# A change to a kernel

A Trainium2 kernel in raw Bass. Each change is traced through the code before it is run; then its result is given, and at the end why.

## The kernel

This version passes the check below. Lines that stand in the diff are not repeated here, as marked.

~~~python
from contextlib import ExitStack
import concourse.bass as bass
from concourse import mybir
ALU = mybir.AluOpType
ACT = mybir.ActivationFunctionType
AX = mybir.AxisListType
F32 = mybir.dt.float32
I32 = mybir.dt.int32
U32 = mybir.dt.uint32
FR = mybir.dt.float32r
P = 128
BATCH, FIELDS, EMBED, MAPS = 512, 64, 16, 128
HID1, HID2 = 512, 256
BB = P
NBB = BATCH // BB
COLS = 512
CB = COLS // EMBED
PER = BB // CB
NCB = BATCH // CB
HT, FT = 16, 8
NI0, NI1, NJ = FIELDS // HT, MAPS // HT, FIELDS // FT
GROUP = 4
RING = 3
X1_RING = 4
W2_PIECE, W2_RING = 4, 4
# ... lines 26 to 33 stand in the diff
             [(1, 2), (1, 4), (1, 6), (2, 7)], [(1, 5), (1, 7), (2, 4), (2, 6)],
             [(PAIR, 0), (PAIR, 2)]]
L1_SPLIT = [2, 1, 2, 1, 0]
L1_PRODUCTS = [[(0, 0, 0, 2, 4)], [(0, 0, 3, 2, 3), (3, 3, 6, 1, 1)], [(0, 1, 2, 2, 3), (3, 2, 7, 1, 1)],
               [(0, 1, 5, 2, 2), (2, 2, 4, 2, 2)], []]
# ... lines 39 to 47 stand in the diff
SB = sum(n > 0 for n in L1_SPLIT)
NS = 2 * NA + SB
assert NG * PER % RING == 0 and NI1 == 2 * X1_RING and SB % 2 == 0 and NA % 2 == 0 and NP % W2_RING == 0
def tiles_of(groups, split, whole):
    return [tile for group, n in zip(groups, split) for tile in (group[:len(group) - n] if whole else group[len(group) - n:])]
L1_WHOLE, L1_PARTS = (tiles_of(L1_GROUPS, L1_SPLIT, whole) for whole in (True, False))
L2_WHOLE, L2_PARTS = (tiles_of(L2_GROUPS[0] + L2_GROUPS[1], L2_SPLIT * 2, whole) for whole in (True, False))
# ... lines 55 to 83 stand in the diff
        def ps(name, shape):
            return ctx.enter_context(nc.psum_tensor(name, shape, F32))
        def sem(name):
            return ctx.enter_context(nc.semaphore(name))
        w0 = sb("w0", [P, len(L1_WHOLE), P])
        w1 = sb("w1", [P, len(L2_WHOLE), P])
        w_high = sb("w_high", [P, NPARTS, P], FR)
        w_low = sb("w_low", [P, NPARTS, P], FR)
        w2 = sb("w2", [P, W2_RING, W2_PIECE, P])
        wt3 = sb("wt3", [P, HID2 // P])
        cin_bias = sb("cin_bias", [P, 3])
        bias3_sum = sb("bias3_sum", [P, 1])
        bt1 = sb("bt1", [P, HID1 // P])
# ... lines 97 to 105 stand in the diff
        x1h = sb("x1h", [P, X1_RING, COLS])
        prod = sb("prod", [P, RING, GROUP, COLS])
        high = sb("high", [P, PARTS, COLS], FR)
        low = sb("low", [P, PARTS, COLS], FR)
        x2 = sb("x2", [P, COLS])
        x2t = sb("x2t", [P, NCH, MAPS])
        x0d = sb("x0d", [P, 2, NCH, 2, FIELDS])
        gram = sb("gram", [P, FIELDS, BB])
        sums = sb("sums", [P, 3, BATCH])
        staged = gram[:, :, :].rearrange("p f b -> p (f b)")
        parts_raw = staged[:, 0:NPARTS * P].rearrange("p (n o) -> p n o", o=P)
        n_second = len(L1_WHOLE) + len(L1_PARTS) - 2
        w0_second = staged[:, NPARTS * P:(NPARTS + n_second) * P].rearrange("p (n o) -> p n o", o=P)
        wt1 = x0f[:, 1, 0:4, :]
        wt2 = x0f[:, 1, 4:6, :].rearrange("p a n -> p (a n)").rearrange("p (k n) -> p k n", n=HID2)
        dense = x0f[0:EMBED, 1, 6, :]
# ... lines 122 to 138 stand in the diff
        x1_ready, x2_ready = sem("x1_ready"), sem("x2_ready")
        sum1_done, sum2_done = sem("sum1_done"), sem("sum2_done")
        sum3_done = sem("sum3_done")
        gram_ps_done, gram_copied = sem("gram_ps_done"), sem("gram_copied")
        w2_in = [sem(f"w2_in{r}") for r in range(W2_RING)]
        w2_used = sem("w2_used")
        mlp_ps_done, mlp_ready = sem("mlp_ps_done"), sem("mlp_ready")
        out_written = sem("out_written")
        def walk(eng, step):
            step(0, 0, 0)
            with eng.Fori(0, NBB - 1) as t:
                for k in range(1, PER + 1):
                    step(t, k, t * PER + k)
            for k in range(1, PER):
                step(NBB - 1, k, PER * (NBB - 1) + k)
        def is_last(c):
            return isinstance(c, int) and c == NCB - 1
# ... lines 156 to 181 stand in the diff
            sp.dma_start(w0_second, ins["w0_second"]).then_inc(w0_in, 16)
            sp.dma_start(cin_bias[:, :], ins["cin_bias"]).then_inc(bias_in, 16)
# ... lines 184 to 209 stand in the diff
            for i in range(X1_RING):
# ... lines 211 to 235 stand in the diff
                        load_w2((n + W2_RING) % NP)
            walk(sp, step)
            sp.wait_ge(prod_ready, groups_before(NCB) - NB)
            sp.dma_start(wt1[:, 0:3, :], ins["wt1"][0:3 * P, :].rearrange("(k p) n -> p k n", p=P)).then_inc(mlp_in, 16)
            sp.dma_start(wt1[0:EMBED, 3, :], ins["wt1"][3 * P:3 * P + EMBED, :]).then_inc(mlp_in, 16)
            sp.dma_start(wt2, ins["wt2"].rearrange("(k p) n -> p k n", p=P)).then_inc(mlp_in, 16)
            sp.dma_start(dense, ins["dense"]).then_inc(mlp_in, 16)
            sp.dma_start(wt3[:, :], ins["wt3"]).then_inc(mlp_in, 16)
            sp.dma_start(bt1[:, :], ins["bt1"]).then_inc(mlp_in, 16)
            sp.dma_start(bt2[:, :], ins["bt2"]).then_inc(mlp_in, 16)
            for n in range(NP - W2_RING):
                sp.wait_ge(w2_used, (NBB - 1) * NP + n + 1)
                load_w2(n + W2_RING)
            sp.wait_ge(mlp_ready, 7)
            sp.dma_start(out.rearrange("b a -> a b"), y[0:1, :]).then_inc(out_written, 16)
# ... lines 251 to 256 stand in the diff
                for at, (i, j) in enumerate(tiles):
                    if i == PAIR:
                        continue
                    rows = slice(HALF if j == 2 * i else 0, P)
                    nc.vector.tensor_tensor(home[rows, at, :], home[rows, at, :], w0_second[rows, n, :],
                                            ALU.add).then_inc(w0_folded, 1)
                    n += 1
            for s, (a, b) in enumerate(((0, len(L1_PARTS)), (len(L1_PARTS), NPARTS))):
                dve.wait_ge(w_high_ready, s + 1)
                nc.vector.tensor_tensor(w_low[:, a:b, :], parts_raw[:, a:b, :], w_high[:, a:b, :].bitcast(F32),
                                        ALU.subtract).then_inc(w_low_ready, 1)
# ... lines 268 to 278 stand in the diff
                else:
                    i, j = GROUPS[place][x][0]
# ... lines 281 to 296 stand in the diff
                        [P, NCH, 2, FIELDS]),
                    pair_mask[:, :].unsqueeze(1).unsqueeze(3).to_broadcast([P, NCH, 2, FIELDS]),
                    ALU.mult).then_inc(bank_copied, 1)
# ... lines 300 to 318 stand in the diff
                    if place != LAYER1 and x % 2 == 0:
# ... lines 320 to 335 stand in the diff
                    earlier.append(split + (SPLIT[place][x] > 0))
                    if k and (place, x) == (FIRST, 5):
# ... lines 338 to 344 stand in the diff
            walk(dve, step)
            g_last = groups_before(NCB) - NB - 1
            low_part(SECOND, NA - 1, splits_before(NCB) - SB - 1, g_last % RING)
            dve.wait_ge(x2_ready, NCB)
            sum_dims(x2, 1, NCB - 1, sum2_done)
        @block.scalar
        def _(act):
            act.wait_ge(w0_folded, n_second)
            nc.scalar.activation(w_high[:, 0:len(L1_PARTS), :], parts_raw[:, 0:len(L1_PARTS), :],
                                 ACT.Copy).then_inc(w_high_ready, 1)
            act.wait_ge(parts_in, 16)
            nc.scalar.activation(w_high[:, len(L1_PARTS):, :], parts_raw[:, len(L1_PARTS):, :],
                                 ACT.Copy).then_inc(w_high_ready, 1)
            act.wait_ge(bias_in, 16)
            nc.scalar.mul(bias3_sum[:, :], cin_bias[:, 2:3], float(EMBED)).then_inc(sum3_done, 1)
            def high_part(place, x, g, split, buf):
                count = SPLIT[place][x]
                slots = part_slots(split, count)
                if not (isinstance(split, int) and split < 2):
                    act.wait_ge(split_used, split - 1)
                act.wait_ge(prod_ready, g + 1)
# ... lines 366 to 388 stand in the diff
                if r == 0:
                    act.wait_ge(gram_ps_done, c + 1)
                to = gram[:, :, q * CB:(q + 1) * CB].rearrange("h f (n r a) -> h r n a f", n=NCH, r=4)[:, r]
                nc.scalar.activation(to, g_ps[:, r, :].rearrange("h (n a f) -> h n a f", n=NCH, a=2),
                                     ACT.Copy).then_inc(gram_copied, 1)
            def store_sum3(t):
                act.wait_ge(sum3_done, t + 1)
# ... lines 396 to 432 stand in the diff
            act.wait_ge(mlp_in, 16 * 7)
            for m in range(HID1 // P):
                act.wait_ge(mlp_ps_done, m + 1)
                nc.scalar.activation(hid1[:, m, :], g_ps[:, m, :], ACT.Relu, bias=bt1[:, m:m + 1]).then_inc(mlp_ready, 1)
            for m in range(HID2 // P):
                act.wait_ge(mlp_ps_done, HID1 // P + m + 1)
                nc.scalar.activation(hid2[:, m, :], l2_ps[:, m, :], ACT.Relu, bias=bt2[:, m:m + 1]).then_inc(mlp_ready, 1)
            act.wait_ge(mlp_ps_done, HID1 // P + HID2 // P + 1)
            nc.scalar.activation(y[0:1, :], t_ps[0:1, :], ACT.Copy).then_inc(mlp_ready, 1)
        @block.tensor
        def _(pe):
            def wait_bank(n):
                if not (isinstance(n, int) and n == 0):
                    pe.wait_ge(bank_copied, n)
            def turn(to, rows, n):
                a, m = rows.base_partition(), rows.partition_size()
                unit = ident[a:a + m, a:a + m]
# ... lines 450 to 501 stand in the diff
                        mm = nc.tensor.matmul(g_ps[:, r, n * P:(n + 1) * P], x2t[rows, n, :],
                                              x0d[rows, b, n, :, :].rearrange("p a f -> p (a f)"), start=True, stop=True)
                mm.then_inc(gram_ps_done, 1)
            def layer3(t):
                for n in range(NP):
                    pe.wait_ge(w2_in[n % W2_RING], 16 * (NP // W2_RING * t + n // W2_RING + 1))
                    for e in range(W2_PIECE):
                        f = n * W2_PIECE + e
                        mm = nc.tensor.matmul(l1_ps[:, 0:BB], w2[:, n % W2_RING, e, :], gram[:, f, :],
# ... lines 511 to 529 stand in the diff
                        pe.wait_ge(x1_ready, c + 1)
# ... lines 531 to 560 stand in the diff
            pe.wait_ge(sum1_done, NCB)
            pe.wait_ge(sum2_done, NCB)
            pe.wait_ge(sum3_done, NBB + 1)
            for m in range(HID1 // P):
                for n in range(4):
                    rows = P if n < 3 else EMBED
                    rhs = sums[:, n, :] if n < 3 else dense
                    mm = nc.tensor.matmul(g_ps[:, m, :], wt1[0:rows, n, m * P:(m + 1) * P], rhs, start=n == 0, stop=n == 3)
                mm.then_inc(mlp_ps_done, 1)
            for m in range(HID2 // P):
                for n in range(HID1 // P):
                    pe.wait_ge(mlp_ready, n + 1)
                    mm = nc.tensor.matmul(l2_ps[:, m, :], wt2[:, n, m * P:(m + 1) * P], hid1[:, n, :],
                                          start=n == 0, stop=n == HID1 // P - 1)
                mm.then_inc(mlp_ps_done, 1)
            for n in range(HID2 // P):
                pe.wait_ge(mlp_ready, HID1 // P + n + 1)
                mm = nc.tensor.matmul(t_ps[0:1, :], wt3[:, n:n + 1], hid2[:, n, :], start=n == 0, stop=n == HID2 // P - 1)
            mm.then_inc(mlp_ps_done, 1)
def kernel(**inputs):
    import numpy as np
    import concourse.bacc as bacc
    from concourse.bass_utils import run_bass_kernel_spmd
    a = {name: np.asarray(value) for name, value in inputs.items()}
    w0, w1, w2 = a["L0_rec_W0"], a["L0_rec_W1"], a["L0_rec_W2"]
    w0_hf = w0.reshape(MAPS, NI0, HT, NJ, FT).transpose(1, 3, 2, 4, 0).reshape(NI0, NJ, P, MAPS)
    w0_fh = w0.reshape(MAPS, NJ, FT, NI0, HT).transpose(3, 1, 4, 2, 0).reshape(NI0, NJ, P, MAPS)
    w1_hf = w1.reshape(MAPS, NI1, HT, NJ, FT).transpose(1, 3, 2, 4, 0).reshape(NI1, NJ, P, MAPS)
    def w0_tile(i, j):
# ... lines 590 to 598 stand in the diff
        "w1_whole": np.stack([w1_hf[i, j] for i, j in L2_WHOLE], axis=1),
        "w1_parts": np.stack([w1_hf[i, j] for i, j in L2_PARTS], axis=1),
        "w2": w2.reshape(MAPS, MAPS, FIELDS).transpose(1, 2, 0),
        "cin_bias": np.stack([a["L0_rec_b0"], a["L0_rec_b1"], a["L0_rec_b2"]], axis=1),
        "wt1": a["W_top1"], "wt2": a["W_top2"],
        "wt3": a["W_top3"].reshape(HID2 // P, P).T,
        "bt1": a["b_top1"].reshape(HID1 // P, P).T,
        "bt2": a["b_top2"].reshape(HID2 // P, P).T,
# ... lines 607 to 618 stand in the diff
~~~

## The check

Each version is built for the chip and then run in the instruction-level simulator with its race detector on. The run must end, and the outputs must be finite and agree with the reference within bounds. A version can fail by a data race, a semaphore race, a deadlock, NaN or inf, wrong values, a read of memory that it has not written, or a refusal by the build. The simulator fills memory that was never written with NaN and refuses most reads of bytes that still belong to an earlier tile.

## Change 1, to the kernel above

~~~diff
--- before.py
+++ after.py
@@ -26,8 +26,8 @@
 NP = FIELDS // W2_PIECE
 NCH = COLS // P
 X0_DMAS = NJ + NI0
-DPG = 4
-NX = EMBED // DPG
+GF = P // CB
+NGA = FIELDS // GF
 HALF = P // 2
 PAIR = "pair"
 L1_GROUPS = [[(0, 0), (0, 2), (0, 4), (0, 6)], [(0, 3), (0, 5), (0, 7), (3, 6)],
@@ -39,9 +39,19 @@
 L2_GROUPS = [[[(i, j + n) for n in range(GROUP)] for i in range(s * NI1 // 2, (s + 1) * NI1 // 2)
               for j in range(0, NJ, GROUP)] for s in range(2)]
 L2_SPLIT = [2, 1] * (NI1 // 2)
-FIRST, LAYER1, SECOND = range(3)
-GROUPS = {FIRST: L2_GROUPS[0], LAYER1: L1_GROUPS, SECOND: L2_GROUPS[1]}
-SPLIT = {FIRST: L2_SPLIT, LAYER1: L1_SPLIT, SECOND: L2_SPLIT}
+QF = FIELDS // 4
+START_GROUPS = [[(0, 0)], [(0, 2), (0, 3), (1, 2), (PAIR, 0)], [(0, 5), (1, 4), (1, 5), (2, 4)],
+                [(0, 7), (1, 7), (0, 4), (0, 6)], [(PAIR, 2), (3, 6)], [(1, 6), (2, 7)], [(2, 6)]]
+START_SPLIT = [0, 0, 0, 2, 1, 2, 1]
+START_QUARTER = [0, 1, 2, 3, 3, 3, 3]
+START_PRODUCTS = [[(0, 0, 0, 1, 1)], [(0, 0, 2, 1, 2), (2, 1, 2, 1, 1)], [(0, 0, 5, 1, 1), (1, 1, 4, 1, 2), (3, 2, 4, 1, 1)],
+                  [(0, 0, 7, 1, 1), (1, 1, 7, 1, 1), (2, 0, 4, 2, 2)], [(1, 3, 6, 1, 1)],
+                  [(0, 1, 6, 1, 1), (1, 2, 7, 1, 1)], [(0, 2, 6, 1, 1)]]
+QG = NGA // 4
+FIRST, LAYER1, SECOND, START = range(4)
+GROUPS = {FIRST: L2_GROUPS[0], LAYER1: L1_GROUPS, SECOND: L2_GROUPS[1], START: START_GROUPS}
+SPLIT = {FIRST: L2_SPLIT, LAYER1: L1_SPLIT, SECOND: L2_SPLIT, START: START_SPLIT}
+PRODUCTS = {LAYER1: L1_PRODUCTS, START: START_PRODUCTS}
 PARTS = 3
 NA, NB = len(L2_GROUPS[0]), len(L1_GROUPS)
 NG = 2 * NA + NB
@@ -55,29 +65,23 @@
 NPARTS = len(L1_PARTS) + len(L2_PARTS)
 STEP = [(FIRST, x) for x in range(NA)] + [(LAYER1, x) for x in range(NB)] + [(SECOND, x) for x in range(NA)]
 LAST_STEP = [(place, x) for place, x in STEP if place != LAYER1]
+START_G = len(START_GROUPS)
+START_S = sum(n > 0 for n in START_SPLIT)
 def groups_before(c):
-    return NG * c + NB
+    return NG * c + START_G
 def splits_before(c):
-    return NS * c + SB
-def x0_copied(t):
-    return NX if isinstance(t, int) and t == 0 else 12 * t + 2
-class TransposeBank:
-    def __init__(self, t, k, c):
-        self.has_x0 = k == 2 and not isinstance(c, int)
-        if k == 0:
-            self.x2t = 12 * NBB - 1
-            self.x0d = NX + 1
-        else:
-            self.x2t = 12 * t + (0, 6, 8, 14, 16)[k] - (4 if isinstance(c, int) and k == 3 else 0)
-            self.x0d = self.x2t + 1
-        self.x0 = self.x0d + 1
+    return NS * c + START_S
+def x2_use(c):
+    return NCB * 2 - 1 if isinstance(c, int) and c == NCB - 1 else 2 * c + 2
+def x0_use(c):
+    return 0 if isinstance(c, int) and c == 0 else 2 * c - 1
 def repeat_each(rows, n):
     (step, r), (cs, cols) = rows.ap
     return bass.AP(rows.tensor, rows.offset, [[step, r], [0, n], [cs, cols]])
 def repeat_set(rows, n):
     (step, r), (cs, cols) = rows.ap
     return bass.AP(rows.tensor, rows.offset, [[0, n], [step, r], [cs, cols]])
-def dlrm_tower(nc, ins, tables, out):
+def dlrm_tower(nc, ins, out):
     with ExitStack() as ctx:
         def sb(name, shape, dt=F32):
             return ctx.enter_context(nc.sbuf_tensor(name, shape, dt))
@@ -97,9 +101,10 @@
         bt2 = sb("bt2", [P, HID2 // P])
         ident = sb("ident", [P, P])
         pair_mask = sb("pair_mask", [P, 2])
-        ids = sb("ids", [P, NBB, FIELDS], I32)
-        emb = sb("emb", [P, FIELDS, EMBED])
-        x0 = sb("x0", [P, HALF, EMBED])
+        table_rows = sb("table_rows", [P, NCB, NGA], I32)
+        first_row = sb("first_row", [P, NGA], I32)
+        emb = sb("emb", [P, 2, NGA, EMBED])
+        x0 = sb("x0", [FIELDS, COLS])
         x0f = sb("x0f", [P, 2, NJ, COLS])
         x0h = sb("x0h", [P, NI0, COLS])
         x1 = sb("x1", [P, COLS])
@@ -122,17 +127,19 @@
         hid1 = x0f[:, 0, 0:4, :]
         hid2 = x0f[:, 0, 4:6, :]
         y = x0f[:, 0, 6, :]
-        x0_dram = nc.dram_tensor("x0_dram", (NBB, FIELDS, BB * EMBED), F32, kind="Internal").ap()
+        x0_dram = nc.dram_tensor("x0_dram", (NCB, FIELDS, COLS), F32, kind="Internal").ap()
         l1_ps = ps("l1_ps", [P, COLS])
         l2_ps = ps("l2_ps", [P, 2, COLS])
         t_ps = ps("t_ps", [P, COLS])
         g_ps = ps("g_ps", [P, 4, COLS])
-        ids_in, ident_in, mask_in, bias_in = sem("ids_in"), sem("ident_in"), sem("mask_in"), sem("bias_in")
+        ids_in, rows_ready = sem("ids_in"), sem("rows_ready")
+        ident_in, mask_in, bias_in = sem("ident_in"), sem("mask_in"), sem("bias_in")
         w0_in, w1_in, parts_in, mlp_in = sem("w0_in"), sem("w1_in"), sem("parts_in"), sem("mlp_in")
         w0_folded, w_high_ready, w_low_ready = sem("w0_folded"), sem("w_high_ready"), sem("w_low_ready")
-        gathered = sem("gathered")
+        gathered = [sem(f"gathered{r}") for r in range(2)]
+        gathered0 = [sem(f"gathered0_{v}") for v in range(4)]
         bank_filled, bank_copied = sem("bank_filled"), sem("bank_copied")
-        x0_stored, x0_in = sem("x0_stored"), sem("x0_in")
+        x0_stored, x0_in, x0_rows_in = sem("x0_stored"), sem("x0_in"), sem("x0_rows_in")
         x1h_in = [sem(f"x1h_in{r}") for r in range(X1_RING)]
         prod_ready, prod_used = sem("prod_ready"), sem("prod_used")
         high_ready, low_ready, split_used = sem("high_ready"), sem("low_ready"), sem("split_used")
@@ -156,26 +163,27 @@
         def groups(k, c):
             split = 0
             for n, (place, x) in enumerate(LAST_STEP if is_last(c) else STEP):
-                yield n, place, x, (NB + NG * k + n) % RING, split
+                yield n, place, x, (START_G + NG * k + n) % RING, split
                 split += SPLIT[place][x] > 0
         def part_slots(split, count):
             return slice(0, 2) if count == 2 else slice(2, 3)
         block = ctx.enter_context(nc.Block())
         @block.gpsimd
         def _(pool):
-            pool.wait_ge(ids_in, 16)
-            for t in range(NBB):
-                if t:
-                    pool.wait_ge(bank_copied, x0_copied(t - 1))
-                for f in range(FIELDS):
-                    nc.gpsimd.indirect_dma_start(
-                        out=emb[:, f, :], out_offset=None, in_=tables[f],
-                        in_offset=bass.IndirectOffsetOnAxis(ap=ids[:, t, f:f + 1].bitcast(U32), axis=0),
-                    ).then_inc(gathered, 16)
-                pool.wait_ge(gathered, 16 * FIELDS * (t + 1))
+            def lookup(c, b, g, done):
+                nc.gpsimd.indirect_dma_start(
+                    out=emb[:, b, g, :], out_offset=None, in_=ins["table"],
+                    in_offset=bass.IndirectOffsetOnAxis(ap=table_rows[:, c, g:g + 1].bitcast(U32), axis=0)).then_inc(done, 16)
+            pool.wait_ge(rows_ready, 1)
+            for c in range(NCB):
+                if c >= 2:
+                    pool.wait_ge(x0_stored, 16 * (c + 2))
+                for g in range(NGA):
+                    lookup(c, c % 2, g, gathered[c % 2] if c else gathered0[g // QG])
         @block.sync
         def _(sp):
-            sp.dma_start(ids[:, :, :], ins["ids"].rearrange("(t p) f -> p t f", p=P)).then_inc(ids_in, 16)
+            sp.dma_start(table_rows[:, :, :], ins["ids"]).then_inc(ids_in, 16)
+            sp.dma_start(first_row[:, :], ins["first_row"]).then_inc(ids_in, 16)
             sp.dma_start(ident[:, :], ins["ident"]).then_inc(ident_in, 16)
             sp.dma_start(w0[:, :, :], ins["w0_first"][:, 0:len(L1_WHOLE), :]).then_inc(w0_in, 16)
             sp.dma_start(parts_raw[:, 0:len(L1_PARTS), :], ins["w0_first"][:, len(L1_WHOLE):, :]).then_inc(w0_in, 16)
@@ -184,26 +192,31 @@
             sp.dma_start(parts_raw[:, len(L1_PARTS):, :], ins["w1_parts"]).then_inc(parts_in, 16)
             sp.dma_start(w1[:, :, :], ins["w1_whole"]).then_inc(w1_in, 16)
             sp.dma_start(pair_mask[:, :], ins["pair_mask"]).then_inc(mask_in, 16)
-            def store_x0(t):
-                for half in range(2):
-                    sp.dma_start(x0_dram[t, :, half * HALF * EMBED:(half + 1) * HALF * EMBED],
-                                 x0[half * HALF:(half + 1) * HALF, :, :].rearrange("f b d -> f (b d)")).then_inc(x0_stored, 16)
-            def load_x0(t, q, b):
-                rows = x0_dram[t, :, q * COLS:(q + 1) * COLS]
-                for i in range(NI0):
-                    sp.dma_start(x0h[:, i, :], repeat_each(rows[HT * i:HT * (i + 1), :], FT)).then_inc(x0_in, 16)
-                for j in range(NJ):
-                    sp.dma_start(x0f[:, b, j, :], repeat_set(rows[FT * j:FT * (j + 1), :], HT)).then_inc(x0_in, 16)
+            def store_x0(c, b, g, n):
+                sp.dma_start(x0_dram[c, GF * g:GF * (g + n), :].rearrange("(g l) (b d) -> l b g d", l=GF, d=EMBED),
+                             emb[:, b, g:g + n, :]).then_inc(x0_stored, 16)
+            def load_x0h(c, i):
+                sp.dma_start(x0h[:, i, :], repeat_each(x0_dram[c, HT * i:HT * (i + 1), :], FT)).then_inc(x0_in, 16)
+            def load_x0f(c, b, j):
+                sp.dma_start(x0f[:, b, j, :], repeat_set(x0_dram[c, FT * j:FT * (j + 1), :], HT)).then_inc(x0_in, 16)
             def load_x1(i):
                 sp.dma_start(x1h[:, i % X1_RING, :],
                              repeat_each(x1[HT * i:HT * (i + 1), :], FT)).then_inc(x1h_in[i % X1_RING], 16)
             def load_w2(n):
                 sp.dma_start(w2[:, n % W2_RING, :, :],
                              ins["w2"][:, n * W2_PIECE:(n + 1) * W2_PIECE, :]).then_inc(w2_in[n % W2_RING], 16)
-            sp.wait_ge(bank_copied, x0_copied(0))
-            store_x0(0)
-            sp.wait_ge(x0_stored, 32)
-            load_x0(0, 0, 0)
+            for v in range(4):
+                sp.wait_ge(gathered0[v], 16 * QG)
+                store_x0(0, 0, QG * v, QG)
+                if v:
+                    sp.wait_ge(x0_in, 16 * 3 * v)
+                sp.wait_ge(x0_stored, 16 * (v + 1))
+                load_x0h(0, v)
+                load_x0f(0, 0, 2 * v)
+                load_x0f(0, 0, 2 * v + 1)
+            sp.dma_start(x0[:, :], x0_dram[0]).then_inc(x0_rows_in, 16)
+            sp.wait_ge(gathered[1], 16 * NGA)
+            store_x0(1, 1, 0, NGA)
             for n in range(W2_RING):
                 load_w2(n)
             sp.wait_ge(x1_ready, 1)
@@ -211,25 +224,29 @@
                 load_x1(i)
             def step(t, k, c):
                 if not is_last(c):
-                    if k == PER - 1:
-                        sp.wait_ge(x0_stored, 32 * (t + 2))
-                    elif k == 0:
-                        sp.wait_ge(prod_ready, NB)
-                    load_x0(t + (k + 1) // PER, (k + 1) % PER, (k + 1) % 2)
+                    if k == 0:
+                        sp.wait_ge(prod_ready, START_G)
+                    sp.wait_ge(x0_stored, 16 * (c + 5))
+                    for i in range(NI0):
+                        load_x0h(c + 1, i)
+                    for j in range(NJ):
+                        load_x0f(c + 1, (k + 1) % 2, j)
+                    sp.wait_ge(bank_filled, x0_use(c) + 1)
+                    sp.dma_start(x0[:, :], x0_dram[c + 1]).then_inc(x0_rows_in, 16)
                 for i in range(X1_RING):
                     sp.wait_ge(prod_ready, groups_before(c) + 2 * i + 2)
                     load_x1(X1_RING + i)
                 if is_last(c):
                     return
+                if not isinstance(c, int) or c < NCB - 2:
+                    sp.wait_ge(gathered[k % 2], 16 * NGA * (PER // 2 * t + (k + 2 + k % 2) // 2))
+                    store_x0(c + 2, k % 2, 0, NGA)
                 sp.wait_ge(sum1_done, c + 2)
                 load_x1(0)
                 load_x1(1)
                 for i in range(2, X1_RING):
                     sp.wait_ge(prod_ready, groups_before(c) + NA + NB + 2 * i + 2)
                     load_x1(i)
-                if TransposeBank(t, k, c).has_x0:
-                    sp.wait_ge(bank_copied, x0_copied(t + 1))
-                    store_x0(t + 1)
                 if k == PER:
                     for n in range(NP):
                         sp.wait_ge(w2_used, t * NP + n + 1)
@@ -251,6 +268,9 @@
             sp.wait_ge(out_written, 16)
         @block.vector
         def _(dve):
+            dve.wait_ge(ids_in, 32)
+            nc.vector.tensor_tensor(table_rows[:, :, :], table_rows[:, :, :], first_row[:, :].unsqueeze(1).to_broadcast([P, NCB, NGA]),
+                                    ALU.add).then_inc(rows_ready, 1)
             dve.wait_ge(w0_in, 16 * 3)
             n = 0
             for home, tiles in ((w0, L1_WHOLE), (parts_raw, L1_PARTS)):
@@ -268,11 +288,12 @@
             def product(place, x, g, lows, buf, b):
                 if not (isinstance(g, int) and g < RING):
                     dve.wait_ge(prod_used, g - (RING - 1))
+                if not (isinstance(lows, int) and lows == 0):
                     dve.wait_ge(low_ready, lows)
-                if place == LAYER1:
+                if place in PRODUCTS:
                     parts = [(prod[:, buf, s:s + n, :], x0h[:, i, :].unsqueeze(1).to_broadcast([P, n, COLS]),
-                              x0f[:, b, j:j + (n - 1) * step + 1:step, :]) for s, i, j, step, n in L1_PRODUCTS[x]]
-                    for s, (kind, i) in enumerate(L1_GROUPS[x]):
+                              x0f[:, b, j:j + (n - 1) * step + 1:step, :]) for s, i, j, step, n in PRODUCTS[place][x]]
+                    for s, (kind, i) in enumerate(GROUPS[place][x]):
                         if kind == PAIR:
                             for rows, e in ((slice(HALF, P), i), (slice(0, HALF), i + 1)):
                                 parts.append((prod[rows, buf, s, :], x0h[HALF:P, e, :], x0f[HALF:P, b, 2 * e + 1, :]))
@@ -281,16 +302,16 @@
                     parts = [(prod[:, buf, :, :], x1h[:, i % X1_RING, :].unsqueeze(1).to_broadcast([P, GROUP, COLS]),
                               x0f[:, b, j:j + GROUP, :])]
                 for to, left, right in parts:
-                    ins_ = nc.vector.tensor_tensor(to, left, right, ALU.mult)
-                ins_.then_inc(prod_ready, 1)
+                    made = nc.vector.tensor_tensor(to, left, right, ALU.mult)
+                made.then_inc(prod_ready, 1)
             def low_part(place, x, split, buf):
                 count = SPLIT[place][x]
                 slots = part_slots(split, count)
                 dve.wait_ge(high_ready, split + 1)
                 nc.vector.tensor_tensor(low[:, slots, :], prod[:, buf, len(GROUPS[place][x]) - count:len(GROUPS[place][x]), :],
                                         high[:, slots, :].bitcast(F32), ALU.subtract).then_inc(low_ready, 1)
-            def x0_diagonal(index, b):
-                dve.wait_ge(bank_filled, index + 1)
+            def x0_diagonal(c, b):
+                dve.wait_ge(bank_filled, x0_use(c) + 1)
                 nc.vector.tensor_tensor(
                     x0d[:, b, :, :, :],
                     t_ps[:, 0:NCH * FIELDS].rearrange("p (n f) -> p n f", f=FIELDS).unsqueeze(2).to_broadcast(
@@ -300,19 +321,19 @@
             def sum_dims(x, layer, c, done):
                 nc.vector.tensor_reduce(sums[:, layer, bass.ds(c * CB, CB)],
                                         x[:, :].rearrange("p (b d) -> p b d", d=EMBED), AX.X, ALU.add).then_inc(done, 1)
+            split = 0
+            for x in range(START_G):
+                if START_QUARTER.index(START_QUARTER[x]) == x:
+                    dve.wait_ge(x0_in, 16 * 3 * (START_QUARTER[x] + 1))
+                product(START, x, x, sum(n > 0 for n in START_SPLIT[:max(x - RING + 1, 0)]), x % RING, 0)
+                if x and START_SPLIT[x - 1]:
+                    low_part(START, x - 1, split, (x - 1) % RING)
+                    split += 1
             dve.wait_ge(mask_in, 16)
-            x0_diagonal(NX, 0)
-            dve.wait_ge(x0_in, 16 * X0_DMAS)
-            split = 0
-            for x in range(NB):
-                product(LAYER1, x, x, x - RING + 1, x % RING, 0)
-                if x:
-                    low_part(LAYER1, x - 1, split, (x - 1) % RING)
-                    split += 1
+            x0_diagonal(0, 0)
             dve.wait_ge(x1_ready, 1)
             sum_dims(x1, 0, 0, sum1_done)
             def step(t, k, c):
-                bank = TransposeBank(t, k, c)
                 g0, s0 = groups_before(c), splits_before(c)
                 earlier = []
                 for n, place, x, buf, split in groups(k, c):
@@ -320,16 +341,10 @@
                         dve.wait_ge(x1h_in[x // 2], 16 * (2 * c + (1 if place == FIRST else 2)))
                     if (place, x) == (LAYER1, 0):
                         dve.wait_ge(x0_in, 16 * X0_DMAS * (c + 2))
-                    if n >= RING:
-                        lows = s0 + earlier[n - RING]
-                    elif k:
-                        lows = s0 - (RING - 1) + n
-                    else:
-                        lows = min(SB, NB - RING + 1 + n)
+                    lows = s0 + earlier[n - RING] if n >= RING else s0 - (RING - 1) + n
                     product(place, x, g0 + n, lows, buf, (k + 1) % 2 if place == LAYER1 else k % 2)
                     if n == 0:
-                        if k:
-                            low_part(SECOND, NA - 1, s0 - 1, (NB + NG * k - 1) % RING)
+                        low_part(*(SECOND, NA - 1) if k else (START, START_G - 1), s0 - 1, (START_G + NG * k - 1) % RING)
                     elif SPLIT[last[0]][last[1]]:
                         low_part(last[0], last[1], s0 + last[3], last[2])
                     last = (place, x, buf, split)
@@ -338,7 +353,7 @@
                         dve.wait_ge(x2_ready, c)
                         sum_dims(x2, 1, c - 1, sum2_done)
                     if not is_last(c) and (place, x) == (SECOND, 2):
-                        x0_diagonal(bank.x0d, (k + 1) % 2)
+                        x0_diagonal(c + 1, (k + 1) % 2)
                     if not is_last(c) and (place, x) == (SECOND, 3):
                         dve.wait_ge(x1_ready, c + 2)
                         sum_dims(x1, 0, c + 1, sum1_done)
@@ -366,23 +381,14 @@
                 nc.scalar.activation(high[:, slots, :],
                                      prod[:, buf, len(GROUPS[place][x]) - count:len(GROUPS[place][x]), :],
                                      ACT.Copy).then_inc(high_ready, 1)
-            def copy_x0(index, n):
-                act.wait_ge(bank_filled, index + n + 1)
-                for half in range(2):
-                    ins_ = nc.scalar.activation(
-                        x0[half * HALF:(half + 1) * HALF, :, n * DPG:(n + 1) * DPG].rearrange("f b d -> f d b"),
-                        t_ps[0:FIELDS, :].rearrange("f (d b) -> f d b", d=DPG)[:, :, half * HALF:(half + 1) * HALF],
-                        ACT.Copy)
-                ins_.then_inc(bank_copied, 1)
-            def store_x1(used):
-                act.wait_ge(prod_used, used)
+            def store_x1():
                 nc.scalar.activation(x1[:, :], l1_ps[:, :], ACT.Identity, bias=cin_bias[:, 0:1]).then_inc(x1_ready, 1)
             def store_x2(c, b):
                 act.wait_ge(split_used, splits_before(c) + NS - SB * is_last(c))
                 nc.scalar.activation(x2[:, :], l2_ps[:, b, :], ACT.Identity,
                                      bias=cin_bias[:, 1:2]).then_inc(x2_ready, 1)
-            def store_x2t(bank):
-                act.wait_ge(bank_filled, bank.x2t + 1)
+            def store_x2t(c):
+                act.wait_ge(bank_filled, x2_use(c) + 1)
                 nc.scalar.activation(x2t[:, :, :].rearrange("p n h -> p (n h)"), t_ps[:, :],
                                      ACT.Copy).then_inc(bank_copied, 1)
             def store_gram(c, q, r):
@@ -396,37 +402,35 @@
                 act.wait_ge(w2_used, NP * t + NP)
                 nc.scalar.activation(sums[:, 2, bass.ds(t * BB, BB)], l1_ps[:, 0:BB], ACT.Identity,
                                      bias=bias3_sum[:, 0:1]).then_inc(sum3_done, 1)
-            for n in range(NX):
-                copy_x0(0, n)
-            for x in range(SB):
-                high_part(LAYER1, x, x, x, x % RING)
-            store_x1(NB)
+            split = 0
+            for x, count in enumerate(START_SPLIT):
+                if count:
+                    high_part(START, x, x, split, x % RING)
+                    split += 1
+            act.wait_ge(split_used, START_S)
+            store_x1()
             def step(t, k, c):
-                bank = TransposeBank(t, k, c)
                 g0, s0 = groups_before(c), splits_before(c)
-                if bank.has_x0:
-                    act.wait_ge(x0_stored, 32 * (t + 1))
                 for n, place, x, buf, split in groups(k, c):
                     if SPLIT[place][x]:
                         high_part(place, x, g0 + n, s0 + split, buf)
                     if k and (place, x) == (FIRST, 0):
                         store_x2(c - 1, (k - 1) % 2)
                     if k and (place, x) == ((SECOND, 0) if is_last(c) else (LAYER1, 0)):
-                        store_x2t(bank)
+                        store_x2t(c - 1)
                     if not is_last(c) and (place, x) == (SECOND, 0):
                         for r in range(X1_RING):
                             act.wait_ge(x1h_in[r], 16 * (2 * c + 2))
                         act.wait_ge(sum1_done, c + 1)
-                        store_x1(g0 + NA + NB)
+                        act.wait_ge(prod_used, g0 + NA + NB)
+                        store_x1()
                     if k and place == SECOND and 1 <= x <= 4:
                         store_gram(c - 1, (k - 1) % PER, x - 1)
-                    if bank.has_x0 and place == SECOND and x in (4, 5, 6, 7):
-                        copy_x0(bank.x0, x - 4)
                 if k == PER:
                     store_sum3(t)
             walk(act, step)
             store_x2(NCB - 1, (NCB - 1) % 2)
-            store_x2t(TransposeBank(NBB, 0, NCB))
+            store_x2t(NCB - 1)
             for r in range(4):
                 store_gram(NCB - 1, PER - 1, r)
             store_sum3(NBB - 1)
@@ -450,52 +454,46 @@
                 if n == 0:
                     return nc.tensor.matmul(to, rows, unit, start=True, stop=True)
                 return nc.tensor.transpose(to, rows, unit)
-            def transpose_x0(index, n):
-                wait_bank(index + n)
-                for e in range(DPG):
-                    mm = turn(t_ps[0:FIELDS, e * BB:(e + 1) * BB], emb[:, :, n * DPG + e], e)
+            def transpose_x0(c):
+                pe.wait_ge(x0_rows_in, 16 * (c + 1))
+                wait_bank(x0_use(c))
+                for n in range(NCH):
+                    mm = turn(t_ps[:, n * FIELDS:(n + 1) * FIELDS], x0[:, n * P:(n + 1) * P], n)
                 mm.then_inc(bank_filled, 1)
-            def transpose_x0d(index, q):
-                wait_bank(index)
-                half, at = divmod(q * CB, HALF)
-                rows = x0[half * HALF:(half + 1) * HALF, at:at + CB, :].rearrange("f b d -> f (b d)")
-                for n in range(NCH):
-                    mm = turn(t_ps[:, n * FIELDS:(n + 1) * FIELDS], rows[:, n * P:(n + 1) * P], n)
-                mm.then_inc(bank_filled, 1)
-            def contract(place, x, g, split, buf, acc, whole, whole_at, parts_at):
-                tiles, count = len(GROUPS[place][x]), SPLIT[place][x]
-                start = (place, x) in ((FIRST, 0), (LAYER1, 0))
-                stop = (place, x) in ((SECOND, NA - 1), (LAYER1, NB - 1))
+            def contract(place, x, g, split, buf, acc):
+                tiles, count = GROUPS[place][x], SPLIT[place][x]
+                start = (place, x) in ((FIRST, 0), (LAYER1, 0), (START, 0))
+                stop = (place, x) in ((SECOND, NA - 1), (LAYER1, NB - 1), (START, len(START_GROUPS) - 1))
+                layer1 = place in PRODUCTS
                 pe.wait_ge(prod_ready, g + 1)
-                for n in range(tiles - count):
-                    mm = nc.tensor.matmul(acc, whole[:, whole_at + n, :], prod[:, buf, n, :], start=start and n == 0,
-                                          stop=stop and not count and n == tiles - 1)
-                mm.then_inc(prod_used, 1)
+                for n, tile in enumerate(tiles[:len(tiles) - count]):
+                    weights = w0[:, L1_WHOLE.index(tile), :] if layer1 else w1[:, L2_WHOLE.index(tile), :]
+                    mm = nc.tensor.matmul(acc, weights, prod[:, buf, n, :], start=start and n == 0,
+                                          stop=stop and not count and n == len(tiles) - 1)
+                if count < len(tiles):
+                    mm.then_inc(prod_used, 1)
                 if not count:
                     return
                 pe.wait_ge(low_ready, split + 1)
                 slots = part_slots(split, count)
-                for n in range(count):
-                    at, s = parts_at + n, slots.start + n
-                    nc.tensor.matmul(acc, w_high[:, at, :], high[:, s, :], start=False, stop=False)
+                for n, tile in enumerate(tiles[len(tiles) - count:]):
+                    at = L1_PARTS.index(tile) if layer1 else len(L1_PARTS) + L2_PARTS.index(tile)
+                    s = slots.start + n
+                    mm = nc.tensor.matmul(acc, w_high[:, at, :], high[:, s, :], start=False, stop=False)
+                    if n == 0 and count == len(tiles):
+                        mm.then_inc(prod_used, 1)
                     nc.tensor.matmul(acc, w_high[:, at, :], low[:, s, :], start=False, stop=False)
                     mm = nc.tensor.matmul(acc, w_low[:, at, :], high[:, s, :], start=False,
                                           stop=stop and n == count - 1)
                 mm.then_inc(split_used, 1)
-            def weights_at(place, x):
-                if place == LAYER1:
-                    split = sum(L1_SPLIT[:x])
-                    return sum(len(g) for g in L1_GROUPS[:x]) - split, split
-                split = sum(L2_SPLIT[:x]) + (sum(L2_SPLIT) if place == SECOND else 0)
-                return GROUP * (x + NA * (place == SECOND)) - split, len(L1_PARTS) + split
-            def transpose_x2(c, bank):
+            def transpose_x2(c):
                 pe.wait_ge(x2_ready, c + 1)
-                wait_bank(bank.x2t)
+                wait_bank(x2_use(c))
                 for n in range(NCH):
                     mm = nc.tensor.transpose(t_ps[:, n * P:(n + 1) * P], x2[:, n * P:(n + 1) * P], ident[:, :])
                 mm.then_inc(bank_filled, 1)
-            def make_gram(b, bank):
-                wait_bank(bank.x2t + 1)
+            def make_gram(c, b):
+                wait_bank(x2_use(c) + 1)
                 for n in range(NCH):
                     for r in range(4):
                         rows = slice(32 * r, 32 * r + 32)
@@ -511,19 +509,15 @@
                                               start=f == 0, stop=f == FIELDS - 1)
                     mm.then_inc(w2_used, 1)
             pe.wait_ge(ident_in, 16)
-            pe.wait_ge(gathered, 16 * FIELDS)
-            for n in range(NX):
-                transpose_x0(0, n)
-            transpose_x0d(NX, 0)
             pe.wait_ge(w_low_ready, 1)
             split = 0
-            for x in range(NB):
-                contract(LAYER1, x, x, split, x % RING, l1_ps[:, :], w0, *weights_at(LAYER1, x))
-                split += L1_SPLIT[x] > 0
+            for x in range(START_G):
+                contract(START, x, x, split, x % RING, l1_ps[:, :])
+                split += START_SPLIT[x] > 0
+            transpose_x0(0)
             pe.wait_ge(w1_in, 16)
             pe.wait_ge(w_low_ready, 2)
             def step(t, k, c):
-                bank = TransposeBank(t, k, c)
                 g0, s0 = groups_before(c), splits_before(c)
                 for n, place, x, buf, split in groups(k, c):
                     if (place, x) == (LAYER1, 0):
@@ -531,30 +525,25 @@
                         if k == 1:
                             pe.wait_ge(sum3_done, t + 1)
                     if place == LAYER1:
-                        contract(place, x, g0 + n, s0 + split, buf, l1_ps[:, :], w0, *weights_at(place, x))
+                        contract(place, x, g0 + n, s0 + split, buf, l1_ps[:, :])
                     else:
-                        contract(place, x, g0 + n, s0 + split, buf, l2_ps[:, k % 2, :], w1, *weights_at(place, x))
+                        contract(place, x, g0 + n, s0 + split, buf, l2_ps[:, k % 2, :])
                     if k and (place, x) == (FIRST, NA - 1):
-                        transpose_x2(c - 1, bank)
-                    if (place, x) == (FIRST if is_last(c) else LAYER1, NA - 1 if is_last(c) else NB - 1):
+                        transpose_x2(c - 1)
+                    if (place, x) == ((FIRST, NA - 1) if is_last(c) else (LAYER1, NB - 1)):
                         if k:
-                            make_gram((k - 1) % 2, bank)
+                            make_gram(c - 1, (k - 1) % 2)
                         if not is_last(c):
-                            transpose_x0d(bank.x0d, (k + 1) % PER)
-                    if bank.has_x0 and place == SECOND and x in (2, 3, 4, 5):
-                        if x == 2:
-                            pe.wait_ge(gathered, 16 * FIELDS * (t + 2))
-                        transpose_x0(bank.x0, x - 2)
+                            transpose_x0(c + 1)
                 if k == PER:
                     pe.wait_ge(x1_ready, c + 2)
                     pe.wait_ge(gram_copied, 4 * c)
                     layer3(t)
-                if k >= 1:
+                if k:
                     pe.wait_ge(x2_ready, c)
             walk(pe, step)
-            bank = TransposeBank(NBB, 0, NCB)
-            transpose_x2(NCB - 1, bank)
-            make_gram((NCB - 1) % 2, bank)
+            transpose_x2(NCB - 1)
+            make_gram(NCB - 1, (NCB - 1) % 2)
             pe.wait_ge(gram_copied, 4 * NCB)
             layer3(NBB - 1)
             pe.wait_ge(mlp_in, 16 * 7)
@@ -590,9 +579,13 @@
         if i == PAIR:
             return np.concatenate([w0_hf[j + 1, 2 * j + 3, HALF:], w0_hf[j, 2 * j + 1, HALF:]])
         return w0_hf[i, j]
+    tables = [a[f"tbl_{f}"] for f in range(FIELDS)]
+    first_row = np.cumsum([0] + [x.shape[0] for x in tables[:-1]]).astype(np.int32)
     l1_tiles = L1_WHOLE + L1_PARTS
     arrays = {
-        "ids": a["ids"],
+        "table": np.concatenate(tables),
+        "first_row": np.repeat(first_row.reshape(NGA, GF).T, CB, axis=0),
+        "ids": a["ids"].reshape(NCB, CB, NGA, GF).transpose(3, 1, 0, 2).reshape(P, NCB, NGA),
         "dense": a["dense_ctx"].T,
         "w0_first": np.stack([w0_tile(i, j) for i, j in l1_tiles], axis=1),
         "w0_second": np.stack([w0_fh[i, j] for i, j in l1_tiles if i != PAIR], axis=1),
@@ -607,12 +600,11 @@
         "ident": np.eye(P, dtype=np.float32),
         "pair_mask": (np.arange(P)[:, None] // EMBED % 2 == np.arange(2)).astype(np.float32),
     }
-    arrays.update({f"tbl_{f}": a[f"tbl_{f}"] for f in range(FIELDS)})
     arrays = {name: np.ascontiguousarray(x) for name, x in arrays.items()}
     nc = bacc.Bacc("TRN2", target_bir_lowering=False, num_devices=1)
     aps = {name: nc.dram_tensor(f"in_{name}", x.shape, mybir.dt.from_np(x.dtype), kind="ExternalInput").ap()
            for name, x in arrays.items()}
     out = nc.dram_tensor("out", (BATCH, 1), F32, kind="ExternalOutput").ap()
-    dlrm_tower(nc, aps, [aps[f"tbl_{f}"] for f in range(FIELDS)], out)
+    dlrm_tower(nc, aps, out)
     r = run_bass_kernel_spmd(nc, [{f"in_{name}": x for name, x in arrays.items()}], core_ids=[0])
     return r.results[0]["out"]
~~~

### Trace

1. Inventory in diff order.
 - Constants: GF=P//CB=4, NGA=16. START_GROUPS has 7 groups, with START_SPLIT [0,0,0,2,1,2,1], START_QUARTER and START_PRODUCTS, giving START_G=7 and START_S=4. groups_before and splits_before take new offsets. x2_use and x0_use replace TransposeBank.
 - Buffers: table_rows, first_row, emb [P,2,16,16], x0 [64,512], x0_dram per chunk. Semaphores: rows_ready, gathered[2], gathered0[4], x0_rows_in.
 - Pool: lookups per chunk from one table. SP: quarter stores and loads, per-chunk loads, x0 rows.
 - DVE: index add, PRODUCTS, START loop, x0_diagonal(c), new `lows`, and the low part at n == 0.
 - ACT: START high parts, store_x1 without its argument, x2t by chunk, copy_x0 gone.
 - PE: transpose_x0 from x0 rows, contract by tile index, START loop followed by transpose_x0(0).
 - Host: concatenated table, permuted ids.

2. Indices. Row p = l*32+b holds field 4g+l. `np.repeat(first_row.reshape(NGA, GF).T, CB, axis=0)` and the ids transpose (3,1,0,2) agree with that. The add runs on VectorE. DVE waits `ids_in, 32`, the total of both DMAs, and Pool waits rows_ready. This closes.

3. Is the emb ring safe? Chunk c gathers into emb[c%2] after x0_stored 16*(c+2). Chunk 2 needs 64, the four quarter stores of chunk 0. Chunk 3 needs 80, the store of chunk 1. SP waits 16*(c+5) before it issues store c+2, so only one store is in flight. Gather counts: c=0 waits gathered[0] at 256; c=1 waits gathered[1] at 512; c=4 (k=4, t=0) waits gathered[0] at 256*3, and chunk 6 is the third even chunk after 2 and 4. The last store, c=13 (k=1, t=3 in the tail), writes chunk 15: gathered[1] at 256*(6+2)=256*8, and the odd chunks number 8. It holds.

4. Store layout. The destination "l b g d" has l stride 512 and b stride 16, so (l b) is 128 steps of 16, matching emb's partitions. Contents are field-major rows. Quarter v stores fields 16v..16v+15, exactly the rows of x0h v and x0f 2v, 2v+1. `sp.wait_ge(x0_in, 16 * 3 * v)` keeps the quarters' counts apart.

5. START tiles. Parts of L1: (0,4),(0,6),(3,6),(1,6),(2,7),(2,6). START tails: (0,4),(0,6) | (3,6) | (1,6),(2,7) | (2,6), the same set. Wholes number 12 on both sides. Products: group 1 slots 0-1 are (0,2),(0,3), slot 2 is (1,2), slot 3 is PAIR 0 with x0h 0,1 and x0f 1,3, present after quarter 1. Group 3 uses 4:7:2, giving 4 and 6. Every quarter wait covers its operands.

6. t_ps bank numbering. x0_use(0)=0, x0_use(1)=1, x2_use(0)=2, x0_use(2)=3, x2_use(1)=4, up to x0_use(15)=29, x2_use(14)=30, x2_use(15)=31. PE order is transpose_x0(0), transpose_x0(1), transpose_x2(0), transpose_x0(2), which matches the numbers. Each fill waits for the previous copy through wait_bank.

7. Does overwriting x0h and x0f in step c meet readers? Step c-1's final SP wait is prod_ready groups_before(c-1)+8+5+8, every group of that step. For c=0 it is START_G. That closes.

8. START ring on DVE. product 3: prod_used>=1. product 5: `lows` sums START_SPLIT[:3], 0. product 6: START_SPLIT[:4], 1, prod_used>=4. low_part runs for x-1: after product 4 it handles group 3 (split 0), after product 5 group 4 (split 1), after product 6 group 5 (split 2). The loop ends at x=6. Is group 6, whose START_SPLIT is 1, given its low part there? No: only x-1 is handled, so low_ready stops at 3.

9. Where is group 6's low part? In DVE's step(0,0,0), at n == 0: `low_part(*(SECOND, NA - 1) if k else (START, START_G - 1), s0 - 1, ...)`, with s0-1 = 3 and buf 0. The numbers are right, but it comes after product(FIRST,0), and between the START loop and the step stand `dve.wait_ge(mask_in, 16)`, `x0_diagonal(0, 0)`, `dve.wait_ge(x1_ready, 1)` and sum_dims.

10. What does x0_diagonal(0,0) need? `dve.wait_ge(bank_filled, x0_use(c) + 1)`, that is bank_filled>=1. Every bank_filled increment is on PE, in transpose_x0 and transpose_x2. The first is transpose_x0(0), placed after the whole START loop.

11. Can PE finish the START loop? contract(START,6): tiles [(2,6)], count 1, so no whole tile and no early exit at `if not count: return`. It executes `pe.wait_ge(low_ready, split + 1)` with split=3, so low_ready>=4. Groups 3, 4 and 5 supply 3. The fourth increment is the DVE instruction of step 9, which is behind the bank_filled wait on DVE's own in-order stream. DVE waits on PE and PE waits on DVE. PE cannot move transpose_x0(0) ahead of its sequencer's semaphore wait.

12. Is there any other supplier or a second cycle? low_ready is incremented only in low_part. Removing the diagonal from the picture would still leave `dve.wait_ge(x1_ready, 1)`: ACT's store_x1 waits `split_used, START_S` = 4, and the fourth split_used comes from contract(START,6). A third loop exists too, since product(FIRST,0) waits x1h_in, loaded from x1. The old startup differed: L1_SPLIT's last entry is 0, so its x-1 loop reached every split group, and its diagonal fill preceded the contractions on PE.

13. Does anything fail earlier? SBUF use falls (emb 4096 to 2048 bytes, x0 4096 to 2048). Operand forms of transpose_x0 are [64,128] with the 64-wide identity into [128,64] of one bank, legal. High slots alternate 2,1,2,1, as part_slots wants. No prior race was found up to the stall.

14. Weighing: the stall depends on no timing, since in every schedule DVE stops at bank_filled>=1 and PE at low_ready>=4. The forecast is a deadlock at startup, before any output is written.

Verdict before the run: it deadlocks (chance of passing: 3 in 100).

### Result

The version deadlocked.

~~~text
DeadlockException: Deadlock detected!
simulate(): machine quiescent with 24 timeline(s) still parked — deadlock:
  core 0 I-1518: parked on SemWait { wait: SyncWait { sync_type: semaphore, id: 118, ant_name: Some("bank_filled"), wait_mode: sem_ge_imm, wait_value: Some(1), wait_reg: None }, receive_overhead_ns: 7 }
  core 0 I-249: parked on SemWait { wait: SyncWait { sync_type: semaphore, id: 120, ant_name: Some("x0_stored"), wait_mode: sem_ge_imm, wait_value: Some(96), wait_reg: None }, receive_overhead_ns: 8 }
  core 0 I-2983: parked on SemWait { wait: SyncWait { sync_type: semaphore, id: 131, ant_name: Some("split_used"), wait_mode: sem_ge_imm, wait_value: Some(4), wait_reg: None }, receive_overhead_ns: 8 }
  core 0 I-4057: parked on SemWait { wait: SyncWait { sync_type: semaphore, id: 130, ant_name: Some("low_ready"), wait_mode: sem_ge_imm, wait_value: Some(4), wait_reg: None }, receive_overhead_ns: 29 }
[cut]
~~~

## Trying a fix

Steps 8 to 12 found this: `bank_filled` 1 is `x0_diagonal(0, 0)` on DVE, `low_ready` 4 is PE's `contract` of START group 6, `split_used` 4 is ACT's wait for `START_S`. `x0_stored` 96 is Pool waiting before chunk 4. Group 6 needs its low part before the diagonal.

~~~diff
--- before.py
+++ after.py
@@ -330,4 +330,5 @@
                     low_part(START, x - 1, split, (x - 1) % RING)
                     split += 1
+            low_part(START, START_G - 1, split, (START_G - 1) % RING)
             dve.wait_ge(mask_in, 16)
             x0_diagonal(0, 0)
@@ -345,5 +346,6 @@
                     product(place, x, g0 + n, lows, buf, (k + 1) % 2 if place == LAYER1 else k % 2)
                     if n == 0:
-                        low_part(*(SECOND, NA - 1) if k else (START, START_G - 1), s0 - 1, (START_G + NG * k - 1) % RING)
+                        if k:
+                            low_part(SECOND, NA - 1, s0 - 1, (START_G + NG * k - 1) % RING)
                     elif SPLIT[last[0]][last[1]]:
                         low_part(last[0], last[1], s0 + last[3], last[2])
~~~

The moved low part has split 3 and buffer 0. It waits for `high_ready` 4, which needs only `split_used` 2 and `prod_ready` 7, both reachable. PE then gets `low_ready` 4, fills the bank, and ACT gets `split_used` 4. Guarding the old call with `if k` keeps the total, so later waits for `s0 - (RING - 1) + n` still match. The stall may hide a race or a wrong value in the steady steps; none shows in the printed counts. Chance of passing: 87 in 100.

The patched version passed the check.

The run confirms that the misplaced low part was the whole stall, and no hidden race or wrong value appeared; the patched version was not run on a chip. The patch cures the fault and keeps every START group and the new lookups. It gives up only one deferral: DVE waits for `high_ready` 4 with no product issued in between. The two hunks were tested only together.

## Why change 1 failed

The deciding rule is from the code: each engine meets its waits in program order, so work that another engine must see before it can answer has to be issued ahead of the wait for that answer. Before the change the last startup group had split 0, so nothing was left over past the loop, and PE filled the diagonal's bank before the contractions. A chip would hang too (not run); the Trainium skill's page on debugging hangs lists unsatisfiable semaphore waits as a cause.

The trace in hindsight. The forecast was right. Steps 8 to 11 decided it, and they hold when recounted. Step 12's second loop, through `store_x1`, shows in the message as a wait of ACT; its third, through x1h_in, is not reached in the failing run. The failing run alone left the later gather and bank counts of steps 3 and 6 untested. The patched version went through them and passed. Step 7 is inexact: where `k == PER`, waits for `w2_used` follow the last `prod_ready` wait of SP's step, so that one is not the final wait; its conclusion stands, because the `prod_ready` wait still comes before the next step's loads. With the drawn inputs the values of step 2 agreed.

To carry over. When a software-pipelined startup handles item x - 1 inside its loop, check whether the last item has such work left over, and whether every wait between the loop and that leftover can be met without it.
